# DLRM forward pass: embedding lookups, pairwise dot products, three-layer top network

A Trainium2 kernel in raw Bass, and a series of changes to it. Each change is traced through the code, then its result is given.

Eight of the 26 tables are looked up by matrix products: the scalar engine copies each table into `t_hi`, the vector engine forms the remainder `t_lo`, both engines build one-hot rows, and the tensor engine sums the products in a PSUM buffer named by `p_picked`. The other 18 tables are gathered by indirect DMAs into `X`, transposed together with the dense features in six groups, and copied into `XT` next to the looked-up columns. For each tile of 128 samples, `gram` forms all pairwise products in `pG[0]` and `pG[1]`, the vector and scalar engines copy them into `Z`, and three layers of matmuls, the first two with bias and ReLU, produce `y`. Every engine runs its own instruction stream, and only the counted semaphores order one stream against another.

## The inputs

The reference program's inputs, by name, type and shape:

~~~text
r_dense_features: float32 [512, 128]
ids: int32 [512, 26]
tbl_0: float32 [12500, 128]
tbl_1: float32 [1000, 128]
tbl_2: float32 [12500, 128]
tbl_3: float32 [1250, 128]
tbl_4: float32 [125000, 128]
tbl_5: float32 [1000, 128]
tbl_6: float32 [1250, 128]
tbl_7: float32 [1000, 128]
tbl_8: float32 [12500, 128]
tbl_9: float32 [1250, 128]
tbl_10: float32 [1250, 128]
tbl_11: float32 [1250, 128]
tbl_12: float32 [1000, 128]
tbl_13: float32 [1250, 128]
tbl_14: float32 [12500, 128]
tbl_15: float32 [1000, 128]
tbl_16: float32 [12500, 128]
tbl_17: float32 [12500, 128]
tbl_18: float32 [1250, 128]
tbl_19: float32 [12500, 128]
tbl_20: float32 [1000, 128]
tbl_21: float32 [1000, 128]
tbl_22: float32 [1000, 128]
tbl_23: float32 [1000, 128]
tbl_24: float32 [1250, 128]
tbl_25: float32 [12500, 128]
W_top1: float32 [607, 512]
b_top1: float32 [512]
W_top2: float32 [512, 256]
b_top2: float32 [256]
W_top3: float32 [256, 1]
~~~

## The kernel

This version passes the check below.

~~~python
from contextlib import ExitStack
import concourse.bass as bass
from concourse import mybir
P = 128
NT = 26
F = NT + 1
BLK = 4
NB = -(-F // BLK)
FP = NB * BLK
D = 128
TB = 128
H1, H2 = 512, 256
N1, N2 = H1 // P, H2 // P
SEL = [1, 5, 7, 12, 15, 20, 21, 22]
NS = len(SEL)
GAT = [f for f in range(NT) if f not in SEL]
RP, RC = 125, 8
NBUF = 3
ACT_ROWS = 2
SLOTS = [1 + f for f in SEL] + [0] + [1 + f for f in GAT]
Q = 4
SQ = TB // Q
HALVES = 2
SH = SQ // HALVES
BLOCKS = [[0, 0, 0, 0, 4, 4, 4],
          [4, 1, 1, 1, 1, 5, 5],
          [5, 5, 2, 2, 2, 2, 6],
          [6, 6, 6, 3, 3, 3, 3]]
assert sorted(sorted((BLOCKS[q][r], r)) for q in range(Q) for r in range(NB)) == \
    [[r, i] for r in range(NB) for i in range(r, NB)]
def block_copies(level):
    copies = []
    for q in range(Q):
        ends = [r + 1 for r in range(NB) if r + 1 == NB or BLOCKS[q][r + 1] != BLOCKS[q][r]][::-1]
        if level < len(ends):
            copies.append((q, BLK * ends[level], BLOCKS[q][ends[level] - 1]))
    return copies
LEVELS = 3
assert block_copies(LEVELS - 1) and not block_copies(LEVELS)
TG = 4
WARM = 10
NX = 1 + len(GAT)
NG = 6
SIZES = [NX // NG + (g < NX % NG) for g in range(NG)]
GROUPS = [(sum(SIZES[:g]), SIZES[g]) for g in range(NG)]
assert max(SIZES) <= TG and NG % 2 == 0
ALU = mybir.AluOpType
ACT = mybir.ActivationFunctionType
F32 = mybir.dt.float32
F32R = mybir.dt.float32r
I32 = mybir.dt.int32
U32 = mybir.dt.uint32
def dlrm_tower(nc, dense, ids, picks, tables, w_dense, w_pairs, w2, w3, b1, b2, out):
    B = dense.shape[0]
    T = B // TB
    with ExitStack() as ctx:
        def sb(name, shape, dt=F32):
            return ctx.enter_context(nc.sbuf_tensor(name, shape, dt))
        def ps(name, shape):
            return ctx.enter_context(nc.psum_tensor(name, shape, F32))
        def sem(name):
            return ctx.enter_context(nc.semaphore(name))
        picks_sb = [sb(f"picks{n}_sb", [P, B], I32) for n in range(NS)]
        table = [sb(f"table{n}", [RP, RC, D]) for n in range(NS)]
        t_hi = [sb(f"t_hi{n}", [RP, RC, D], F32R) for n in range(NBUF)]
        t_lo = [sb(f"t_lo{n}", [RP, RC, D], F32R) for n in range(NBUF)]
        onehot = [sb(f"onehot{n}", [RP, RC, B], F32R) for n in range(NBUF)]
        away = [sb(f"away{n}", [RP, ACT_ROWS, B]) for n in range(2)]
        rows_i = sb("rows_i", [P, RC], I32)
        rows = sb("rows", [P, RC])
        rows_neg = sb("rows_neg", [P, RC])
        picked = sb("picked", [P, NS, B])
        ids_sb = sb("ids_sb", [P, T, NT], I32)
        X = [sb(f"X{i}", [P, NX, D]) for i in range(2)]
        XT = sb("XT", [P, TB, FP])
        denseT = [sb(f"denseT{i}", [P, TB]) for i in range(2)]
        Z = sb("Z", [P, BLK, TB])
        h1 = sb("h1", [P, N1, TB])
        h2 = sb("h2", [P, N2, TB])
        y = sb("y", [1, B])
        w_dense_sb = sb("w_dense_sb", [P, 2, H1])
        wd = sb("wd", [P, H1])
        w_pairs_sb = sb("w_pairs_sb", [P, BLK, H1])
        w2_sb = sb("w2_sb", [P, N1, H2])
        w3_sb = sb("w3_sb", [P, N2])
        b1_sb = sb("b1_sb", [P, N1])
        b2_sb = sb("b2_sb", [P, N2])
        ident = sb("ident", [P, P])
        pT = [ps(f"pT{k}", [P, TG, TB]) for k in range(2)]
        pG = [ps(f"pG{s}", [P, 512]) for s in range(2)]
        p1 = [ps("p1_first", [P, N1 - 1, TB]), ps("p1_last", [P, 1, TB])]
        p2 = [ps(f"p2_{n}", [P, 512]) for n in range(N2)]
        p_picked = [[p2[1], pG[0], pG[1]][(NS - 1 - n) % 3] for n in range(NS)]
        pY = p2[0][0:1, 0:TB]
        ids_in = sem("ids_in")
        dense_in = [sem(f"dense_in{i}") for i in range(2)]
        gathered = [[sem(f"gathered{i}_{g}") for g in range(NG)] for i in range(2)]
        picks_in = [sem(f"picks_in{n}") for n in range(NS)]
        table_in = [sem(f"table_in{n}") for n in range(NS)]
        wd_in = sem("wd_in")
        w1_in = sem("w1_in")
        rest_in = sem("rest_in")
        zeroed = sem("zeroed")
        ident_ready = sem("ident_ready")
        rows_made = sem("rows_made")
        rows_ready = sem("rows_ready")
        rows_neg_ready = sem("rows_neg_ready")
        pads_ready = sem("pads_ready")
        wd_ready = sem("wd_ready")
        hi_ready = sem("hi_ready")
        away_ready = sem("away_ready")
        onehot_dve = sem("onehot_dve")
        onehot_act = sem("onehot_act")
        lo_ready = sem("lo_ready")
        picked_done = sem("picked_done")
        picked_ready = sem("picked_ready")
        xt_picked = sem("xt_picked")
        transposed = [sem(f"transposed{k}") for k in range(2)]
        xt_copied = [sem(f"xt_copied{k}") for k in range(2)]
        gram_done = [sem(f"gram_done{s}") for s in range(2)]
        z_dve = sem("z_dve")
        z_act = sem("z_act")
        l1_done = [sem("l1_first_done"), sem("l1_last_done")]
        h1_ready = [sem("h1_first_ready"), sem("h1_last_ready")]
        l2_done = [sem(f"l2_done{n}") for n in range(N2)]
        h2_ready = [sem(f"h2_ready{n}") for n in range(N2)]
        l3_done = sem("l3_done")
        y_ready = sem("y_ready")
        stored = sem("stored")
        def copy_products(copy, s, level, quadrants):
            for j in quadrants:
                src = pG[s][32 * j:32 * j + FP, 0:SH * FP].rearrange("p (b c) -> p c b", c=FP)
                b = j * SQ + s * SH
                for q, end, i in block_copies(level):
                    last = copy(Z[32 * q:32 * q + end, :, b:b + SH], src[0:end, BLK * i:BLK * i + BLK, :])
            return last
        def copy_group(copy, g):
            x, n = GROUPS[g]
            return copy(XT[:, :, NS + x:NS + x + n].rearrange("p b f -> p f b"), pT[g % 2][:, 0:n, :])
        block = ctx.enter_context(nc.Block())
        @block.sync
        def _(sp):
            sp.dma_start(ids_sb[:], ids.rearrange("(t p) f -> p t f", p=TB)).then_inc(ids_in, 16)
            for n in range(NS):
                sp.dma_start(picks_sb[n][:], picks[n, :].partition_broadcast(P)).then_inc(picks_in[n], 16)
                sp.dma_start(table[n][:], tables[SEL[n]].rearrange("(p c) d -> p c d", c=RC)) \
                    .then_inc(table_in[n], 16)
                if n == 1:
                    for par in range(2):
                        sp.dma_start(X[par][:, 0, :], dense[par * TB:(par + 1) * TB, :]).then_inc(dense_in[par], 16)
            sp.dma_start(w_dense_sb[:], w_dense).then_inc(wd_in, 16)
            sp.dma_start(w_pairs_sb[:], w_pairs).then_inc(w1_in, 16)
            sp.dma_start(w2_sb[:], w2).then_inc(rest_in, 16)
            sp.dma_start(w3_sb[:], w3).then_inc(rest_in, 16)
            sp.dma_start(b1_sb[:], b1).then_inc(rest_in, 16)
            sp.dma_start(b2_sb[:], b2).then_inc(rest_in, 16)
            for t in range(2, T):
                sp.wait_ge(transposed[0], NG // 2 * (t - 2) + 1)
                sp.dma_start(X[t % 2][:, 0, :], dense[t * TB:(t + 1) * TB, :]).then_inc(dense_in[t % 2], 16)
            sp.wait_ge(y_ready, T)
            sp.dma_start(out.rearrange("b o -> o b"), y[:]).then_inc(stored, 16)
            sp.wait_ge(stored, 16)
        @block.gpsimd
        def _(pool):
            pool.iota(rows_i[:], [[1, RC]], base=0, channel_multiplier=RC).then_inc(rows_made, 1)
            pool.memset(ident[:], 0.0).then_inc(zeroed, 1)
            pool.wait_ge(zeroed, 1)
            pool.affine_select(out=ident[:], in_=ident[:], compare_op=ALU.not_equal, fill=1.0, base=0,
                               pattern=[[-1, P]], channel_multiplier=1).then_inc(ident_ready, 1)
            pool.wait_ge(ids_in, 16)
            for t in range(T):
                for g, (x0, n) in enumerate(GROUPS):
                    if t >= 2:
                        pool.wait_ge(transposed[g % 2], NG // 2 * (t - 2) + g // 2 + 1)
                    for x in range(max(x0, 1), x0 + n):
                        f = GAT[x - 1]
                        at = ids_sb[:, t, f:f + 1].bitcast(U32)
                        pool.indirect_dma_start(X[t % 2][:, x, :], None, tables[f], bass.IndirectOffsetOnAxis(at, 0)) \
                            .then_inc(gathered[t % 2][g], 16)
        @block.vector
        def _(dve):
            def copy_transposed(t, g):
                dve.wait_ge(transposed[0], NG // 2 * t + g // 2 + 1)
                if g == 0:
                    dve.tensor_copy(denseT[t % 2][:], pT[0][:, 0, :])
                copy_group(dve.tensor_copy, g).then_inc(xt_copied[0], 1)
            def relu_h2(t):
                dve.wait_ge(l2_done[1], t + 1)
                dve.tensor_scalar(h2[:, 1, :], p2[1][:, 0:TB], b2_sb[:, 1:2], 0.0, ALU.add, ALU.max).then_inc(h2_ready[1], 1)
            dve.wait_ge(rows_made, 1)
            dve.tensor_copy(rows[:], rows_i[:]).then_inc(rows_ready, 1)
            dve.memset(XT[:, :, F:FP], 0.0).then_inc(pads_ready, 1)
            dve.memset(Z[:], 0.0).then_inc(pads_ready, 1)
            dve.wait_ge(rows_ready, 1)
            for n in range(NS):
                dve.wait_ge(picks_in[n], 16)
                if n >= NBUF:
                    dve.wait_ge(picked_done, n - NBUF + 1)
                for c in range(ACT_ROWS, RC):
                    if c == ACT_ROWS + 2:
                        dve.wait_ge(hi_ready, n + 1)
                        dve.tensor_tensor(t_lo[n % NBUF][:], table[n][:], t_hi[n % NBUF][:].bitcast(F32),
                                          ALU.subtract).then_inc(lo_ready, 1)
                    dve.tensor_scalar(onehot[n % NBUF][:, c, :], picks_sb[n][0:RP, :], rows[0:RP, c:c + 1], None,
                                      ALU.is_equal).then_inc(onehot_dve, 1)
            for g in range(0, NG, 2):
                copy_transposed(0, g)
            dve.wait_ge(wd_in, 16)
            dve.tensor_tensor(wd[:], w_dense_sb[:, 0, :], w_dense_sb[:, 1, :], ALU.add).then_inc(wd_ready, 1)
            dve.wait_ge(pads_ready, 2)
            for t in range(T):
                for s in range(HALVES):
                    dve.wait_ge(gram_done[s], t + 1)
                    for level in range(LEVELS):
                        if level >= 1:
                            dve.wait_ge(z_dve, (t * HALVES + s) * LEVELS + level)
                        copy_products(dve.tensor_copy, s, level, (0, 1)).then_inc(z_dve, 1)
                if 1 <= t < T - 1:
                    relu_h2(t - 1)
                if t + 1 < T - 1:
                    for g in range(0, NG, 2):
                        copy_transposed(t + 1, g)
                dve.wait_ge(l1_done[0], t + 1)
                for n in range(N1 - 1):
                    last = dve.tensor_scalar(h1[:, n, :], p1[0][:, n, :], b1_sb[:, n:n + 1], 0.0, ALU.add, ALU.max)
                last.then_inc(h1_ready[0], 1)
                if t == T - 2:
                    copy_transposed(t + 1, 0)
                    relu_h2(t)
                    copy_transposed(t + 1, 2)
                    copy_transposed(t + 1, 4)
            relu_h2(T - 1)
        @block.scalar
        def _(act):
            def copy_transposed(t, g):
                act.wait_ge(transposed[1], NG // 2 * t + g // 2 + 1)
                copy_group(act.copy, g).then_inc(xt_copied[1], 1)
            def copy_product(n):
                act.wait_ge(picked_done, n + 1)
                act.copy(picked[:, n, :], p_picked[n][:]).then_inc(picked_ready, 1)
            def copy_picked(t):
                act.copy(XT[:, :, 0:NS].rearrange("p b f -> p f b"), picked[:, :, t * TB:(t + 1) * TB]) \
                    .then_inc(xt_picked, 1)
            def relu_h2(t):
                act.wait_ge(l2_done[0], t + 1)
                act.activation(h2[:, 0, :], p2[0][:, 0:TB], ACT.Relu, bias=b2_sb[:, 0:1]).then_inc(h2_ready[0], 1)
            def copy_y(t):
                act.wait_ge(l3_done, t + 1)
                act.copy(y[:, t * TB:(t + 1) * TB], pY).then_inc(y_ready, 1)
            act.wait_ge(rows_made, 1)
            act.activation(rows_neg[:], rows_i[:], ACT.Copy, scale=-1.0).then_inc(rows_neg_ready, 1)
            act.wait_ge(rows_neg_ready, 1)
            for n in range(NS):
                act.wait_ge(table_in[n], 16)
                if n >= NBUF:
                    act.wait_ge(picked_done, n - NBUF + 1)
                act.copy(t_hi[n % NBUF][:], table[n][:]).then_inc(hi_ready, 1)
                act.wait_ge(picks_in[n], 16)
                if n >= 2:
                    act.wait_ge(onehot_act, n - 1)
                for c in range(ACT_ROWS):
                    last = act.activation(away[n % 2][:, c, :], picks_sb[n][0:RP, :], ACT.Abs,
                                          bias=rows_neg[0:RP, c:c + 1])
                last.then_inc(away_ready, 1)
                act.wait_ge(away_ready, n + 1)
                act.activation(onehot[n % NBUF][:, 0:ACT_ROWS, :], away[n % 2][:], ACT.Relu, bias=1.0, scale=-1.0) \
                    .then_inc(onehot_act, 1)
                if n >= 2:
                    copy_product(n - 2)
            copy_product(NS - 2)
            copy_transposed(0, 1)
            act.wait_ge(picked_ready, NS - 1)
            act.copy(XT[:, :, 0:NS - 1].rearrange("p b f -> p f b"), picked[:, 0:NS - 1, 0:TB]).then_inc(xt_picked, 1)
            act.wait_ge(picked_done, NS)
            act.copy(XT[:, :, NS - 1], p_picked[NS - 1][:, 0:TB]).then_inc(xt_picked, 1)
            for g in range(3, NG, 2):
                copy_transposed(0, g)
            copy_product(NS - 1)
            act.wait_ge(picked_ready, NS)
            act.wait_ge(pads_ready, 2)
            act.wait_ge(rest_in, 64)
            for t in range(T):
                for s in range(HALVES):
                    act.wait_ge(gram_done[s], t + 1)
                    for level in range(LEVELS):
                        if level >= 1:
                            act.wait_ge(z_act, (t * HALVES + s) * LEVELS + level)
                        copy_products(act.copy, s, level, (2, 3)).then_inc(z_act, 1)
                if 1 <= t < T - 1:
                    relu_h2(t - 1)
                if t + 1 < T - 1:
                    copy_picked(t + 1)
                    copy_transposed(t + 1, 1)
                if 1 <= t < T - 1:
                    copy_y(t - 1)
                if t + 1 < T - 1:
                    copy_transposed(t + 1, 3)
                    copy_transposed(t + 1, 5)
                act.wait_ge(l1_done[1], t + 1)
                act.activation(h1[:, N1 - 1, :], p1[1][:, 0, :], ACT.Relu, bias=b1_sb[:, N1 - 1:N1]) \
                    .then_inc(h1_ready[1], 1)
                if t == T - 2:
                    copy_picked(t + 1)
                    copy_transposed(t + 1, 1)
                    relu_h2(t)
                    copy_transposed(t + 1, 3)
                    copy_y(t)
                    copy_transposed(t + 1, 5)
            relu_h2(T - 1)
            copy_y(T - 1)
        @block.tensor
        def _(pe):
            def warm_up(n):
                for _ in range(n):
                    pe.matmul(pT[0][:, 0, :], ident[:], ident[:], start=True, stop=True)
            def transpose_group(t, g):
                x, n = GROUPS[g]
                if g == 0:
                    pe.wait_ge(dense_in[t % 2], 16 * (t // 2 + 1))
                pe.wait_ge(gathered[t % 2][g], 16 * (n - (g == 0)) * (t // 2 + 1))
                if NG * t + g >= 2:
                    pe.wait_ge(xt_copied[g % 2], NG // 2 * t + g // 2)
                for f in range(n):
                    last = pe.transpose(pT[g % 2][:, f, :], X[t % 2][:, x + f, :], ident[:])
                last.then_inc(transposed[g % 2], 1)
            def gram(t):
                for k in range(2):
                    pe.wait_ge(xt_copied[k], NG // 2 * (t + 1))
                pe.wait_ge(xt_picked, t + 2)
                if t >= 1:
                    pe.wait_ge(z_dve, HALVES * LEVELS * t)
                    pe.wait_ge(z_act, HALVES * LEVELS * t)
                for s in range(HALVES):
                    for i in range(SH):
                        for j in range(Q):
                            x = XT[:, j * SQ + s * SH + i, :]
                            last = pe.matmul(pG[s][32 * j:32 * j + FP, i * FP:(i + 1) * FP], x, x,
                                             start=True, stop=True)
                    last.then_inc(gram_done[s], 1)
            def layer1_dense(t):
                if t >= 1:
                    for k in range(2):
                        pe.wait_ge(h1_ready[k], t)
                for n in range(N1):
                    pe.matmul(p1[n // (N1 - 1)][:, n % (N1 - 1), :], wd[:, n * P:(n + 1) * P], denseT[t % 2][:],
                              start=(n in (0, N1 - 1)), stop=False, skip_group_check=True)
            def layer1_pairs(t, chunks):
                if 0 in chunks:
                    pe.wait_ge(z_dve, HALVES * LEVELS * (t + 1))
                    pe.wait_ge(z_act, HALVES * LEVELS * (t + 1))
                for n in chunks:
                    for m in range(BLK):
                        last = pe.matmul(p1[n // (N1 - 1)][:, n % (N1 - 1), :],
                                         w_pairs_sb[:, m, n * P:(n + 1) * P], Z[:, m, :],
                                         start=False, stop=(m == BLK - 1), skip_group_check=True)
                    if n >= N1 - 2:
                        last.then_inc(l1_done[n - (N1 - 2)], 1)
            def layer2(t):
                pe.wait_ge(h1_ready[0], t + 1)
                if t >= 1:
                    pe.wait_ge(y_ready, t)
                for m in range(N1):
                    if m == N1 - 1:
                        pe.wait_ge(h1_ready[1], t + 1)
                    for n in range(N2):
                        last = pe.matmul(p2[n][:, 0:TB], w2_sb[:, m, n * P:(n + 1) * P], h1[:, m, :],
                                         start=(m == 0), stop=(m == N1 - 1))
                        if m == N1 - 1:
                            last.then_inc(l2_done[n], 1)
            def layer3(t):
                for n in range(N2):
                    pe.wait_ge(h2_ready[n], t + 1)
                    last = pe.matmul(pY, w3_sb[:, n:n + 1], h2[:, n, :], start=(n == 0), stop=(n == N2 - 1))
                last.then_inc(l3_done, 1)
            pe.wait_ge(ident_ready, 1)
            warm_up(WARM)
            for n in range(NS):
                if n >= 3:
                    pe.wait_ge(picked_ready, n - 2)
                pe.wait_ge(hi_ready, n + 1)
                for i, c0 in enumerate([*range(ACT_ROWS, RC, 2), *range(0, ACT_ROWS, 2)]):
                    for part in (t_hi, t_lo):
                        for c in (c0, c0 + 1):
                            if part is t_hi and c >= ACT_ROWS:
                                pe.wait_ge(onehot_dve, (RC - ACT_ROWS) * n + c - ACT_ROWS + 1)
                            elif part is t_hi:
                                pe.wait_ge(onehot_act, n + 1)
                            elif i == 0:
                                pe.wait_ge(lo_ready, n + 1)
                            last = pe.matmul(p_picked[n][:], part[n % NBUF][:, c, :], onehot[n % NBUF][:, c, :],
                                             start=(part is t_hi and c == ACT_ROWS),
                                             stop=(part is t_lo and c == ACT_ROWS - 1))
                    if n == NS - 1 and i == 0:
                        transpose_group(0, 0)
                        transpose_group(0, 1)
                last.then_inc(picked_done, 1)
            for g in range(2, NG):
                transpose_group(0, g)
            pe.wait_ge(pads_ready, 2)
            pe.wait_ge(wd_ready, 1)
            pe.wait_ge(w1_in, 16)
            pe.wait_ge(rest_in, 64)
            for t in range(T):
                gram(t)
                if t + 1 < T - 1:
                    transpose_group(t + 1, 0)
                    transpose_group(t + 1, 1)
                if 1 <= t < T - 1:
                    layer2(t - 1)
                layer1_dense(t)
                if 1 <= t < T - 1:
                    layer3(t - 1)
                layer1_pairs(t, [0])
                if t + 1 < T - 1:
                    transpose_group(t + 1, 2)
                    transpose_group(t + 1, 3)
                layer1_pairs(t, [1])
                if t + 1 < T - 1:
                    transpose_group(t + 1, 4)
                    transpose_group(t + 1, 5)
                layer1_pairs(t, [2, 3])
                if t == T - 2:
                    transpose_group(t + 1, 0)
                    transpose_group(t + 1, 1)
                    layer2(t)
                    transpose_group(t + 1, 2)
                    transpose_group(t + 1, 3)
                    layer3(t)
                    transpose_group(t + 1, 4)
                    transpose_group(t + 1, 5)
            layer2(T - 1)
            layer3(T - 1)
def kernel(**inputs):
    import numpy as np
    import concourse.bacc as bacc
    from concourse.bass_utils import run_bass_kernel_spmd
    ids = np.asarray(inputs["ids"])
    w1 = np.asarray(inputs["W_top1"])
    B = ids.shape[0]
    none = w1.shape[0]
    row = np.full((P, BLK), none)
    for q in range(Q):
        for f in range(F):
            for m in range(BLK):
                g = BLK * BLOCKS[q][f // BLK] + m
                if g < F and (f < g or g // BLK != f // BLK):
                    a, b = sorted((SLOTS[f], SLOTS[g]))
                    row[32 * q + f, m] = D + a * (2 * F - a - 1) // 2 + b - a - 1
    padded = np.concatenate([w1, np.zeros((1, H1), w1.dtype)])
    arrays = {
        "dense": np.asarray(inputs["r_dense_features"]),
        "ids": ids,
        "picks": ids[:, SEL].T,
        "w_dense": np.stack([w1[0:D], w1[none - D:none]], axis=1),
        "w_pairs": padded[row],
        "w2": np.asarray(inputs["W_top2"]).reshape(N1, P, H2).transpose(1, 0, 2),
        "w3": np.asarray(inputs["W_top3"]).reshape(N2, P).T,
        "b1": np.asarray(inputs["b_top1"]).reshape(N1, P).T,
        "b2": np.asarray(inputs["b_top2"]).reshape(N2, P).T,
    }
    for f in range(NT):
        arrays[f"tbl_{f}"] = np.asarray(inputs[f"tbl_{f}"])
    arrays = {f"in_{k}": np.ascontiguousarray(a) for k, a in arrays.items()}
    nc = bacc.Bacc("TRN2", target_bir_lowering=False, num_devices=1)
    ap = {k[3:]: nc.dram_tensor(k, a.shape, mybir.dt.from_np(a.dtype), kind="ExternalInput").ap()
          for k, a in arrays.items()}
    out = nc.dram_tensor("out_y", (B, 1), F32, kind="ExternalOutput").ap()
    dlrm_tower(nc, ap["dense"], ap["ids"], ap["picks"], [ap[f"tbl_{f}"] for f in range(NT)], ap["w_dense"],
               ap["w_pairs"], ap["w2"], ap["w3"], ap["b1"], ap["b2"], out)
    return run_bass_kernel_spmd(nc, [arrays], core_ids=[0]).results[0]["out_y"]
~~~

## The check

Each version is built for the chip and then run in the instruction-level simulator with its race detector on. The run must end, and the outputs must be finite and agree with the reference within bounds. A version can fail by a data race (a PSUM bank conflict among them), a semaphore race, a deadlock, NaN or inf, wrong values, a read of memory that it has not written, or a refusal by the build. The simulator fills memory that was never written with NaN and refuses most reads of bytes that still belong to an earlier tile.

## Change 1, to the kernel above

~~~diff
--- before.py
+++ after.py
@@ -38,7 +38,7 @@
 LEVELS = 3
 assert block_copies(LEVELS - 1) and not block_copies(LEVELS)
 TG = 4
-WARM = 10
+WARM = 6
 NX = 1 + len(GAT)
 NG = 6
 SIZES = [NX // NG + (g < NX % NG) for g in range(NG)]
@@ -237,7 +237,7 @@
                 copy_group(act.copy, g).then_inc(xt_copied[1], 1)
             def copy_product(n):
                 act.wait_ge(picked_done, n + 1)
-                act.copy(picked[:, n, :], p_picked[n][:]).then_inc(picked_ready, 1)
+                act.copy(picked[:, n, :], p_picked[n % 3][:]).then_inc(picked_ready, 1)
             def copy_picked(t):
                 act.copy(XT[:, :, 0:NS].rearrange("p b f -> p f b"), picked[:, :, t * TB:(t + 1) * TB]) \
                     .then_inc(xt_picked, 1)
@@ -272,7 +272,7 @@
             act.wait_ge(picked_ready, NS - 1)
             act.copy(XT[:, :, 0:NS - 1].rearrange("p b f -> p f b"), picked[:, 0:NS - 1, 0:TB]).then_inc(xt_picked, 1)
             act.wait_ge(picked_done, NS)
-            act.copy(XT[:, :, NS - 1], p_picked[NS - 1][:, 0:TB]).then_inc(xt_picked, 1)
+            act.copy(XT[:, :, NS - 1], p_picked[(NS - 1) % 3][:, 0:TB]).then_inc(xt_picked, 1)
             for g in range(3, NG, 2):
                 copy_transposed(0, g)
             copy_product(NS - 1)
@@ -387,7 +387,7 @@
                                 pe.wait_ge(onehot_act, n + 1)
                             elif i == 0:
                                 pe.wait_ge(lo_ready, n + 1)
-                            last = pe.matmul(p_picked[n][:], part[n % NBUF][:, c, :], onehot[n % NBUF][:, c, :],
+                            last = pe.matmul(p_picked[n % 3][:], part[n % NBUF][:, c, :], onehot[n % NBUF][:, c, :],
                                              start=(part is t_hi and c == ACT_ROWS),
                                              stop=(part is t_lo and c == ACT_ROWS - 1))
                     if n == NS - 1 and i == 0:
~~~

The change cuts the warm-up matmuls from ten to six and indexes `p_picked` by `n % 3` in the product matmuls and both reads of them. Two things are to be checked: whether `p_picked[n % 3]` names one and the same buffer for the writer and the readers of every product, and whether the last product's buffer stays untouched by `gram(0)` until `copy_product(NS - 1)` has read it.

With `NS = 8`, the index `(NS - 1 - n) % 3` runs 1, 0, 2 and repeats. Entries 0, 3 and 6 of `p_picked` are `pG[0]`, entries 1, 4 and 7 are `p2[1]`, and entries 2 and 5 are `pG[1]`. Entry `n % 3` is therefore the same buffer as entry `n`, and the matmuls, `copy_product` and the direct copy all use it. Product `n` reuses the buffer of product `n - 3`, and `pe.wait_ge(picked_ready, n - 2)` counts the copies of products 0 to `n - 3`.

Product 7 lies in `p_picked[1]`, which is `p2[1]`, while `gram(0)` writes only `pG[0]` and `pG[1]`. Those last held products 6 and 5, and `act.wait_ge(picked_ready, NS - 1)` sees both copied before `xt_picked` rises to the 2 that `gram(0)` awaits. The next writer of `p2[1]` is `layer2(0)`, behind `gram(1)` and its wait for `z_act` at 6. The scalar engine raises `z_act` only after `act.wait_ge(picked_ready, NS)`.

The six warm-up matmuls write `pT[0]` and touch no semaphore, and the transposes that overwrite it follow on the same engine.

Verdict: it passes the check.

Result: the version passed the check.

## Change 2, on top of change 1

~~~diff
--- before.py
+++ after.py
@@ -90,7 +90,7 @@
         pG = [ps(f"pG{s}", [P, 512]) for s in range(2)]
         p1 = [ps("p1_first", [P, N1 - 1, TB]), ps("p1_last", [P, 1, TB])]
         p2 = [ps(f"p2_{n}", [P, 512]) for n in range(N2)]
-        p_picked = [[p2[1], pG[0], pG[1]][(NS - 1 - n) % 3] for n in range(NS)]
+        p_picked = [pG[0], pG[1], p2[1]]
         pY = p2[0][0:1, 0:TB]
         ids_in = sem("ids_in")
         dense_in = [sem(f"dense_in{i}") for i in range(2)]
~~~

The change replaces the computed `p_picked` list by the three entries `pG[0]`, `pG[1]`, `p2[1]`, which products take in turn by `n % 3`. Two things are to be checked: whether the wait on `picked_ready` at `n - 2` covers each buffer's previous reader, and whether `copy_product(NS - 1)` has finished reading its buffer before `gram(0)` or `layer2(0)` writes there.

Product `n` now uses entry `n % 3` of three: `pG[0]` holds products 0, 3 and 6, `pG[1]` holds 1, 4 and 7, and `p2[1]` holds 2 and 5. Each `copy_product` adds one to `picked_ready`, so the wait at `n - 2` means that products 0 to `n - 3` have been copied. Product `n - 3` is the buffer's previous user, so this place holds.

Product 7 lies in `pG[1]`, which `gram(0)` writes at `s = 1`. Before that, `gram(0)` waits for both `xt_copied` at 3 and `xt_picked` at 2. On the scalar engine the direct copy of product 7 brings `xt_picked` to 2, then `copy_transposed(0, 3)` and `copy_transposed(0, 5)` bring `xt_copied[1]` to 3. Only after them does `copy_product(NS - 1)` read all 512 columns of `pG[1]`. The wait on `z_act` applies only for `t >= 1`.

The counts that `gram(0)` takes from the scalar engine are thus met one instruction before that read, and `xt_copied[0]` comes from the vector engine, which does not wait for it. `pG[1]` fills one 2 KiB bank, and the Trainium skill's page on PSUM says that two engines on one bank and quadrant at once collide, reads included. `layer2(0)` is harmless, since `p2[1]` last held product 5, but the matmuls into `pG[1]` race with the scalar engine's read.

Verdict: it fails with a data race.

Result: the version failed with a data race.

~~~text
PsumBankConflict: PSUM bank conflict (core 0): PE WRITE(pG1) and the earlier Activation READ(pG1) both use PSUM bank 3, partitions 0-31, and nothing orders them: the earlier instruction is Activation instruction #46 and engine PE is only synchronized with Activation instructions through #45. Two engines may not access one 2048-byte PSUM bank within the same 32-partition quadrant at the same time, reads included and whether or not their bytes overlap (here partitions 0-127 on Activation and 0-27 on PE): the bank is one single-ported RAM per partition and the hardware does not arbitrate. On trn2 the NEFF runs to completion and NRT reports TRAINIUM_NC_ERROR_TYPE_PSUM_COLLISION (NRT_EXEC_COMPLETED_WITH_ERR, code 1004), a colliding read can return corrupted data and a colliding Activation or DVE write is mostly dropped; measured for every pairing of a PE write, an Activation read or write and a DVE read or write in one block, clean across quadrants and across banks. Order the two with a semaphore wait, or put them on different banks. (neuron-cc's scheduler fences such pairs, in a pass concourse does not run; Tile serializes the accesses to each PSUM bank.)
[cut]
~~~

## Change 3, to the kernel above

~~~diff
--- before.py
+++ after.py
@@ -377,7 +377,6 @@
             for n in range(NS):
                 if n >= 3:
                     pe.wait_ge(picked_ready, n - 2)
-                pe.wait_ge(hi_ready, n + 1)
                 for i, c0 in enumerate([*range(ACT_ROWS, RC, 2), *range(0, ACT_ROWS, 2)]):
                     for part in (t_hi, t_lo):
                         for c in (c0, c0 + 1):
~~~

The change removes the tensor engine's wait on `hi_ready` at the head of each product. Two things are to be checked: whether the `onehot_dve` counts awaited before the first two `t_hi` matmuls imply that the scalar engine's copy into `t_hi[n % NBUF]` has finished, and whether the `lo_ready` wait orders that copy before all later matmuls of the product.

The first two matmuls of product `n` read rows 2 and 3 of `t_hi[n % NBUF]`, after `onehot_dve` reaches `6n + 1` and `6n + 2`. The vector engine makes rows 2 and 3 of `onehot[n % NBUF]` from `picks_sb[n]` and `rows`, and its `dve.wait_ge(hi_ready, n + 1)` stands under `if c == ACT_ROWS + 2:`, that is, before row 4. Counts 1 and 2 therefore say nothing about the scalar engine's copy of table 0.

For product 0 that copy, `act.copy(t_hi[n % NBUF][:], table[n][:])`, is held back by `rows_made`, `rows_neg_ready` and `table_in[0]` but not by the tensor engine, because its `picked_done` wait begins at `n >= NBUF`. The tensor engine's own `picked_ready` wait begins at `n >= 3`. No semaphore leads from the copy to the two matmuls, or from them to the copy.

The first `t_lo` matmul waits for `lo_ready` at `n + 1`, which the vector engine raises after its wait on `hi_ready`. Matmuls start in program order, so the third and all later ones follow the copy. The first two stay unordered: the tensor engine reads `t_hi[0]` once `onehot_dve` is 1 while the scalar engine's write of the same buffer is still to come, which is a data race.

Verdict: it fails with a data race.

Result: the version failed with a data race.

~~~text
RaceCondition: Single-core race (core 0)
WRITE(t_hi0) without proper synchronization with prior op READ(t_hi0) which is PE instruction #11, but this WRITE is only synchronized with PE instructions through #0.
Prior Instruction I-988 :  PE Matmult wait:S[onehot_dve]>=1 out=[dt.float32@pG0_set:[[512, 128], [1, 512]]] in=[dt.float32r@onehot0_set+1024:[[4096, 125], [1, 512]], dt.float32r@t_hi0_set+256:[[1024, 125], [1, 128]]] start_tensor_calc=True stop_tensor_calc=False tile_size=(128, 128) tile_position=(0, 0) 
Current Instruction I-650 : ACT TensorCopy wait:S[table_in0]>=16 out=[dt.float32r@t_hi0_set:[[1024, 125], [1, 1024]]] in=[dt.float32@table0_set:[[1024, 125], [1, 1024]]]  update:S[hi_ready]++1
~~~
